# Regrouping of the Activation engine's steps for the last round of blocks after the edge loop, and removal of a buffer alias

A Trainium2 kernel in raw Bass, reviewed for correctness before it was run.

## The reference

~~~python
import numpy as np
import jax
import jax.numpy as jnp
def _softmax(x, axis=-1):
    return jax.nn.softmax(x, axis=axis)
def _gelu(x):
    return jax.nn.gelu(x, approximate=True)
def _silu(x):
    return jax.nn.silu(x)
def _sigmoid(x):
    return jax.nn.sigmoid(x)
def _layernorm(x, axis=-1, eps=1e-05):
    m = jnp.mean(x, axis=axis, keepdims=True)
    v = jnp.var(x, axis=axis, keepdims=True)
    return (x - m) / jnp.sqrt(v + eps)
def _scatter_add(tgt, idx, src, axis=0):
    return tgt.at[idx].add(src)
def _segment_sum(src, seg, n):
    return jax.ops.segment_sum(src, seg, n)
kernel_name = 'mk_gnn_ffn_d1_gnn_r8_a15924'
def setup_inputs(seed: int=0):
    np.random.seed(seed)
    _w = jnp.asarray
    def _rec_inputs():
        import jax
        import jax.numpy as jnp
        _gk = jax.random.key(seed)
        x = -0.0003713 + 1 * jax.random.normal(jax.random.fold_in(_gk, 1), (6250, 256), jnp.float32)
        src = jax.random.randint(jax.random.fold_in(_gk, 2), (100000,), 0, 6250, jnp.int32)
        dst = jnp.minimum((6250 * jax.random.uniform(jax.random.fold_in(_gk, 3), (100000,)) ** 2.0).astype(jnp.int32), 49999)
        _o = jnp.argsort(dst, stable=True)
        src = src[_o]
        dst = dst[_o]
        return (x, src, dst)
    x, src, dst = _rec_inputs()
    def _L0_gnn_setup():
        import jax, jax.numpy as jnp
        import numpy as np
        N_NODES = 6250
        N_EDGES = 100000
        D_IN = 256
        D_OUT = 256
        key = jax.random.key(seed)
        k_feat, k_src, k_dst, k_ws, k_wn, k_b = jax.random.split(key, 6)
        feat = jax.random.normal(k_feat, (N_NODES, D_IN), dtype=jnp.float32)
        src = jax.random.randint(k_src, (N_EDGES,), 0, N_NODES)
        dst = jax.random.randint(k_dst, (N_EDGES,), 0, N_NODES)
        scale = 1.0 / np.sqrt(D_IN)
        W_self = jax.random.normal(k_ws, (D_IN, D_OUT), dtype=jnp.float32) * scale
        W_neigh = jax.random.normal(k_wn, (D_IN, D_OUT), dtype=jnp.float32) * scale
        b = jnp.zeros((D_OUT,), dtype=jnp.float32)
        return {'feat': feat, 'W_self': W_self, 'W_neigh': W_neigh, 'b': b, 'src': src, 'dst': dst}
    _L0_gnn_all = _L0_gnn_setup()
    _L0_gnn_in = {k: v for k, v in _L0_gnn_all.items() if k in ('W_self', 'W_neigh', 'b')}
    del _L0_gnn_all
    def _L0_ffn_setup():
        import jax, jax.numpy as jnp
        import numpy as np
        E = 8
        K = 2
        D = 256
        H = 512
        DOUT = 256
        EPS = 1e-05
        key = jax.random.key(seed)
        ks = jax.random.split(key, 9)
        s = 0.02
        return {'x': jax.random.normal(ks[0], (4, 1024, D), jnp.float32), 'gamma': 1.0 + 0.05 * jax.random.normal(ks[1], (D,), jnp.float32), 'beta': 0.05 * jax.random.normal(ks[2], (D,), jnp.float32), 'Wr': 0.01 * jax.random.normal(ks[3], (D, E), jnp.float32), 'br': jnp.zeros((E,), jnp.float32), 'W1': s * jax.random.normal(ks[4], (E, D, H), jnp.float32), 'b1': s * jax.random.normal(ks[5], (E, H), jnp.float32), 'W2': s * jax.random.normal(ks[6], (E, H, DOUT), jnp.float32), 'b2': s * jax.random.normal(ks[7], (E, DOUT), jnp.float32)}
    _L0_ffn_all = _L0_ffn_setup()
    _L0_ffn_in = {k: v for k, v in _L0_ffn_all.items() if k in ('gamma', 'beta', 'Wr', 'br', 'W1', 'b1', 'W2', 'b2')}
    del _L0_ffn_all
    return {'x': x, 'src': src, 'dst': dst, 'L0_gnn_W_self': _L0_gnn_in['W_self'], 'L0_gnn_W_neigh': _L0_gnn_in['W_neigh'], 'L0_gnn_b': _L0_gnn_in['b'], 'L0_ffn_gamma': _L0_ffn_in['gamma'], 'L0_ffn_beta': _L0_ffn_in['beta'], 'L0_ffn_Wr': _L0_ffn_in['Wr'], 'L0_ffn_br': _L0_ffn_in['br'], 'L0_ffn_W1': _L0_ffn_in['W1'], 'L0_ffn_b1': _L0_ffn_in['b1'], 'L0_ffn_W2': _L0_ffn_in['W2'], 'L0_ffn_b2': _L0_ffn_in['b2']}
def reference(x, src, dst, L0_gnn_W_self, L0_gnn_W_neigh, L0_gnn_b, L0_ffn_gamma, L0_ffn_beta, L0_ffn_Wr, L0_ffn_br, L0_ffn_W1, L0_ffn_b1, L0_ffn_W2, L0_ffn_b2):
    import jax
    import jax.numpy as jnp
    def _L0_gnn_ref(feat, W_self, W_neigh, b, src, dst):
        import jax, jax.numpy as jnp
        import numpy as np
        N_NODES = 6250
        N_EDGES = 100000
        D_IN = 256
        D_OUT = 256
        n = feat.shape[0]
        msg = feat[src]
        agg = jax.ops.segment_sum(msg, dst, num_segments=n)
        deg = jax.ops.segment_sum(jnp.ones_like(dst, dtype=feat.dtype), dst, num_segments=n)
        h_neigh = agg / jnp.maximum(deg, 1.0)[:, None]
        out = feat @ W_self + h_neigh @ W_neigh + b
        return out
    def _L0_ffn_ref(x, gamma, beta, Wr, br, W1, b1, W2, b2):
        import jax, jax.numpy as jnp
        import numpy as np
        E = 8
        K = 2
        D = 256
        H = 512
        DOUT = 256
        EPS = 1e-05
        mu = jnp.mean(x, axis=-1, keepdims=True)
        var = jnp.mean(jnp.square(x - mu), axis=-1, keepdims=True)
        xn = (x - mu) * jax.lax.rsqrt(var + EPS) * gamma + beta
        logits = jnp.einsum('bsd,de->bse', xn, Wr) + br
        top_vals, top_idx = jax.lax.top_k(logits, K)
        w = jax.nn.softmax(top_vals, axis=-1)
        w_full = jnp.einsum('bsk,bske->bse', w, jax.nn.one_hot(top_idx, E, dtype=w.dtype))
        y = jnp.zeros(x.shape[:-1] + (DOUT,), x.dtype)
        for e in range(E):
            h = jax.nn.gelu(jnp.einsum('bsd,dh->bsh', xn, W1[e]) + b1[e], approximate=False)
            y_e = jnp.einsum('bsh,hd->bsd', h, W2[e]) + b2[e]
            y = y + y_e * w_full[..., e, None]
        return y
    x = x + _L0_gnn_ref(_layernorm(x, axis=-1), L0_gnn_W_self, L0_gnn_W_neigh, L0_gnn_b, src, dst)
    x = x + _L0_ffn_ref(_layernorm(x, axis=-1)[None], L0_ffn_gamma, L0_ffn_beta, L0_ffn_Wr, L0_ffn_br, L0_ffn_W1, L0_ffn_b1, L0_ffn_W2, L0_ffn_b2)[0]
    return x
_drawn_inputs = setup_inputs
def setup_inputs(seed=0):
    import zlib
    import numpy as np
    out = dict(_drawn_inputs(seed))
    spreads = {'L0_gnn_b': (0.0, 0.1), 'L0_ffn_br': (0.0, 0.1)}
    factors = {'L0_ffn_gamma': 8.0, 'L0_ffn_beta': 6.89, 'L0_ffn_b1': 8.0, 'L0_ffn_b2': 6.081}
    for name, (base, spread) in spreads.items():
        noise = np.random.default_rng([zlib.crc32(name.encode()), seed]).standard_normal(out[name].shape)
        drawn = base * np.exp(spread * noise) if base else spread * noise
        out[name] = jnp.asarray(drawn.astype(out[name].dtype))
    for name, factor in factors.items():
        out[name] = (out[name] * factor).astype(out[name].dtype)
    return out
~~~

## The kernel before

This version passed the check below.

Parts that the change does not touch are left out, as marked.

~~~python
from contextlib import ExitStack
import concourse.bass as bass
from concourse import mybir
P = 128
F32 = mybir.dt.float32
I32 = mybir.dt.int32
ALU = mybir.AluOpType
ACT = mybir.ActivationFunctionType
AX = mybir.AxisListType
EPS = 1e-5
GT = 4
GS = 4
LC = 7
XS = 3
LM = 7
LS = 4
LOWEST = -3.0e38
def build(nc, x, src, dst, w_self, w_neigh, b_gnn, gamma, beta, w_r, b_r, w1, b1, w2, b2, out):
    NP, D = x.shape
    NB = NP // P
    NT = src.shape[1]
    NG = NT // GT
    NI = NG // GS
    DK = D // P
    NE, _, H = w1.shape
    HK = H // P
    R = D + 2
    NJ = (2 * NP + NE * (P - 1)) // P
    LC_N = NB // LC
    assert NB % LC == 0 and NG % GS == 0 and NI == NB and NJ % XS == 0 and NB * NE <= 512
    table = nc.dram_tensor("feature_table", [NP, D], F32, kind="Internal").ap()
    rows_tab = nc.dram_tensor("expert_rows", [NP + P, R], F32, kind="Internal").ap()
    def load_values(engine, row, most, **check):
        return nc.values_load_multi_w_load_instructions(row, engines=[engine], min_val=0, max_val=most, **check)[1]
    unchecked = {"skip_runtime_bounds_check_because": "worked out on the chip from node numbers, within these bounds"}
    with ExitStack() as ctx:
        def sb(name, shape, dt=F32):
            return ctx.enter_context(nc.sbuf_tensor(name, shape, dt))
        def sem(name):
            return ctx.enter_context(nc.semaphore(name))
        bank = [ctx.enter_context(nc.psum_tensor(f"bank{i}", [P, 512], F32)) for i in range(8)]
        res = sb("res", [P, NB, D])
        w2_sb = res[:, :, :].rearrange("p b d -> p (b d)")[:, 0:HK * NE * D].rearrange("p (k e d) -> p k e d", k=HK, e=NE)
        feat = sb("feat", [P, NB, D])
        feat_flat = feat[:, :, :].rearrange("p b d -> p (b d)")
        w1_sb = feat_flat[:, 0:NE * DK * H].rearrange("p (k e h) -> p k e h", k=DK, e=NE)
        w1_of = [feat_flat[:, (NE + s) * DK * H:(NE + s + 1) * DK * H].rearrange("p (k h) -> p k h", k=DK) for s in range(XS)]
        assert (NE + XS) * DK * H <= NB * D
        b1_sb = sb("b1_sb", [P, NE, HK])
        agg = sb("agg", [P, NB + 1, R])
        ring = sb("ring", [P, GS * GT, R])
        pool_a = ring[:, :, :].rearrange("p a r -> p (a r)")
        onehot = sb("onehot", [P, GS, GT, P])
        onehot_flat = onehot[:, :, :, :].rearrange("p a b c -> p (a b c)")
        ws_sb = sb("ws_sb", [P, DK, D])
        wn_sb = sb("wn_sb", [P, DK, D])
        bg_sb = sb("bg_sb", [1, D])
        wr_sb = sb("wr_sb", [P, DK, NE])
        br_sb = sb("br_sb", [P, NE])
        gb_sb = sb("gb_sb", [P, 2, DK])
        ident = sb("ident", [P, P])
        upper = sb("upper", [P, P])
        ones = sb("ones", [P, P])
        zrow = sb("zrow", [P, 1, R])
        iota = sb("iota", [P, P])
        iota_p = sb("iota_p", [P, 1])
        node_no = sb("node_no", [P, NB])
        empty_no = sb("empty_no", [P, 1])
        src_sb = sb("src_sb", [P, NT + 3 * GT], I32)
        idx = sb("idx", [P, GS, GT], I32)
        dst_i = sb("dst_i", [P, NT], I32)
        inside = sb("inside", [P, NT])
        target_all = sb("target", [P, NT + 2 * GT])
        target = target_all[:, 0:NT]
        missed = sb("missed", [P, NT])
        base_i = sb("base_i", [P, NG], I32)
        block_i = sb("block_i", [1, NG], I32)
        in_first = sb("in_first", [P, NG])
        base_f = in_first[0:1, :]
        in_second = sb("in_second", [P, NG])
        n_missed = sb("n_missed", [P, 2])
        missed_i = sb("missed_i", [1, 1], I32)
        stats = sb("stats", [P, NB, 6])
        mv = sb("mv", [P, NB, 2])
        rstd = sb("rstd", [P, NB])
        nmr = sb("nmr", [P, NB])
        stage = sb("stage", [P, D])
        stage_f = sb("stage_f", [P, DK, P])
        experts = sb("experts", [1, NJ // XS, XS + 1], I32)
        BE = NB * NE
        assert 2 * BE <= NT
        def be(t, n):
            return t[:, n * BE:(n + 1) * BE].rearrange("p (b e) -> p b e", e=NE)
        edge_f = target
        logits, choice1 = be(inside, 0), be(inside, 1)
        choice2, work = be(target, 0), be(target, 1)
        both, total = be(missed, 0), be(missed, 1)
        incl = sb("incl", [P, NB, NE])
        incl_flat = incl[:, :, :].rearrange("p b e -> p (b e)")
        stats_flat = stats[:, :, :].rearrange("p b s -> p (b s)")
        dst_flat = dst_i[:, :].bitcast(F32)
        mean_rows = [dst_flat[:, c * D:(c + 1) * D] for c in range(2)]
        normal_rows = [missed[:, c * D:(c + 1) * D] for c in range(2)]
        mean_t = [a.rearrange("p (k t) -> p k t", k=DK) for a in (dst_flat[:, 2 * D:3 * D], incl_flat[:, 0:D])]
        normal_t = [a.rearrange("p (k t) -> p k t", k=DK) for a in (inside[:, BE:BE + D], stats_flat[:, 0:D])]
        nstats = [sb(f"nstats{c}", [P, 6]) for c in range(2)]
        nmv = [sb(f"nmv{c}", [P, 2]) for c in range(2)]
        nscale = [sb(f"nscale{c}", [P, 1]) for c in range(2)]
        nshift = [sb(f"nshift{c}", [P, 1]) for c in range(2)]
        ninv = [sb(f"ninv{c}", [P, 1]) for c in range(2)]
        rounds = sb("rounds", [1, NI + 1, 4], I32)
        upto = sb("upto", [1, NI + 1])
        fine = sb("fine", [1, 2])
        assert 3 * D <= NT and D <= BE and D <= 6 * NB
        v1 = stats_flat[:, 2 * NB:3 * NB]
        v2 = rstd
        i1 = stats_flat[:, 3 * NB:4 * NB]
        p1 = nmr
        p2 = sb("p2", [P, NB])
        slot_f = stats_flat[:, 0:2 * NB].rearrange("p (k b) -> p k b", k=2)
        slot_i = mv[:, :, :].rearrange("p b s -> p (b s)").bitcast(I32).rearrange("p (k b) -> p k b", k=2)
        part_i = base_i[:, 0:2 * NB].rearrange("p (k b) -> p k b", k=2)
        slot_row = stats_flat[:, 4 * NB:6 * NB]
        slot_tile = in_second[:, 0:2 * NB]
        signed_no = in_second[:, 2 * NB:4 * NB]
        tiles_i = sb("tiles_i", [P, NE], I32)
        tiles_f = sb("tiles_f", [P, NE])
        tiles_c = sb("tiles_c", [P, NE])
        offset = sb("offset", [P, NE])
        expert_f = in_first[0:1, 0:NJ]
        hots = [feat_flat[:, NE * DK * H + s * LM * P:NE * DK * H + (s + 1) * LM * P].rearrange("p (m c) -> p m c", m=LM)
                for s in range(LS)]
        behind_b2 = pool_a[:, NE * D:]
        picks = [t[:, n * LM * NJ:(n + 1) * LM * NJ].rearrange("p (m j) -> p m j", m=LM)
                 for n in range(LS // 2) for t in (behind_b2, onehot_flat)]
        steps_5 = 2 * NB // LM
        assert steps_5 * LM == 2 * NB and NE * DK * H + LS * LM * P <= NB * D and LS // 2 * LM * NJ <= GS * GT * P
        of_slot = target[:, 0:NJ]
        is_empty = target[:, NJ:2 * NJ]
        of_choice = inside[:, 0:2 * NJ].rearrange("p (j k) -> p j k", k=2)
        node_i = base_i[:, 0:NJ]
        b2_sb = pool_a[:, 0:NE * D].rearrange("p (e d) -> p e d", e=NE)
        behind = res[:, :, :].rearrange("p b d -> p (b d)")[:, HK * NE * D:]
        reach = behind[0:1, XS * (R + 2 * D):XS * (R + 2 * D) + NJ * NE].rearrange("p (j e) -> p j e", e=NE)
        row = [behind[:, s * R:(s + 1) * R] for s in range(XS)]
        y_out = [behind[:, XS * R + s * D:XS * R + (s + 1) * D] for s in range(XS)]
        xt = [behind[:, XS * (R + D) + s * D:XS * (R + D) + (s + 1) * D].rearrange("p (k t) -> p k t", k=DK) for s in range(XS)]
        weight = [sb(f"weight{s}", [P, 2]) for s in range(XS)]
        row_id = [sb(f"row_id{s}", [P, 1], I32) for s in range(XS)]
        add_id = [sb(f"add_id{s}", [P, 1], I32) for s in range(XS)]
        hid = [pool_a[:, NE * D + s * H:NE * D + (s + 1) * H].rearrange("p (k t) -> p k t", k=HK) for s in range(XS)]
        assert NE * D + max(XS * H, LS // 2 * LM * NJ) <= GS * GT * R and HK * NE * D + XS * (R + 2 * D) + NJ * NE <= NB * D
        assert 2 * NJ <= NT and NJ <= P
        small_in = sem("small_in")
        dst_in = sem("dst_in")
        src_in = sem("src_in")
        x_in = [sem(f"x_in{c}") for c in range(LC_N)]
        w2_in = sem("w2_in")
        w1_in = sem("w1_in")
        b2_in = sem("b2_in")
        consts = sem("consts")
        zeroed = sem("zeroed")
        agg_zero = sem("agg_zero")
        ring_ones = sem("ring_ones")
        var_ready = sem("var_ready")
        root_ready = sem("root_ready")
        stats_ready = sem("stats_ready")
        feat_ready = sem("feat_ready")
        table_out = sem("table_out")
        base_ready = sem("base_ready")
        base_bc = sem("base_bc")
        miss_sum = sem("miss_sum")
        miss_bc = sem("miss_bc")
        miss_ready = sem("miss_ready")
        rounds_ready = sem("rounds_ready")
        idx_ready = sem("idx_ready")
        gathered = [sem(f"gathered{q}") for q in range(GS)]
        hot_ready = sem("hot_ready")
        summed = [sem(f"summed{q}") for q in range(GS)]
        added = [sem(f"added{q}") for q in range(GS)]
        f_staged = sem("f_staged")
        f_turned = sem("f_turned")
        f_copied = sem("f_copied")
        f_product = sem("f_product")
        res_added = sem("res_added")
        m_idx = sem("m_idx")
        m_gathered = sem("m_gathered")
        m_hot = sem("m_hot")
        m_sum = sem("m_sum")
        m_add = sem("m_add")
        edges_done = sem("edges_done")
        deg_max, deg_inv, mean_set, mean_turned, mean_copied, neigh_done = (sem(n) for n in (
            "deg_max", "deg_inv", "mean_set", "mean_turned", "mean_copied", "neigh_done"))
        x1_done, xn_done, row_done, xn_turned, xn_copied, router_done, logit_done = (sem(n) for n in (
            "x1_done", "xn_done", "row_done", "xn_turned", "xn_copied", "router_done", "logit_done"))
        ln = [{n: sem(f"ln{k}_{n}") for n in ("stats", "mv", "var", "root", "scale", "shift", "out")} for k in range(2)]
        x1_out = sem("x1_out")
        chosen = sem("chosen")
        counted = sem("counted")
        rows_done = sem("rows_done")
        rows_out = sem("rows_out")
        hots_ready = [sem(f"hots_ready{s}") for s in range(LS)]
        picks_ready = [sem(f"picks_ready{s}") for s in range(LS)]
        picked = [sem(f"picked{s}") for s in range(LS)]
        lists_summed = sem("lists_summed")
        lists_ready = sem("lists_ready")
        id_set = sem("id_set")
        weight_set = sem("weight_set")
        row_in = [sem(f"row_in{s}") for s in range(XS)]
        row_free = sem("row_free")
        t_done = sem("t_done")
        xt_ready = sem("xt_ready")
        h_done = sem("h_done")
        w1_set = sem("w1_set")
        h_biased = sem("h_biased")
        gelu_done = sem("gelu_done")
        y_done = sem("y_done")
        y_ready = sem("y_ready")
        y_free = sem("y_free")
        y_biased = sem("y_biased")
        y_added = sem("y_added")
        chain = sem("chain")
        gate = sem("gate")
        gate_pe = sem("gate_pe")
        gate_act = sem("gate_act")
        gate_dve = sem("gate_dve")
        block = ctx.enter_context(nc.Block())
        def rows(t):
            return t.rearrange("(b p) d -> p b d", p=P)
        x_v, table_v, out_v = rows(x), rows(table), rows(out[0:NP, :])
        rows_v = rows(rows_tab[0:NP, :])
        def round_work(engine, i):
            first, count, first_before, count_before = load_values(
                engine, rounds[0:1, bass.ds(i, 1), :].rearrange("p o n -> p (o n)"), NB - 2)
            return (first, count), (first_before, count_before), first + count
        def beside(engine, blocks, *steps):
            first, count = blocks
            with engine.If(count == 1):
# ... lines 239 to 320 left out
                        pool.indirect_dma_start(ring[:, q * GT + t, 0:D], None, table,
                                                bass.IndirectOffsetOnAxis(idx[:, q, t:t + 1], 0)).then_inc(gathered[q], 16)
            pool.wait_ge(miss_ready, 1)
            pool.wait_ge(idx_ready, NG + GS - 1)
            n_miss = pool.value_load(missed_i[0:1, 0:1], min_val=0, max_val=NT * P)
            for q in range(GS):
                pool.wait_ge(summed[q], NI + 1)
            with pool.If(n_miss > 0):
                with pool.Fori(0, NT) as t:
                    pool.wait_ge(m_sum, NB * t + 1)
                    pool.tensor_copy(idx[:, 0, 0:1], src_sb[:, bass.ds(t, 1)]).then_inc(m_idx, 1)
                    pool.wait_ge(m_idx, t + 1)
                    pool.sem_inc(gate, 1)
                    pool.indirect_dma_start(ring[:, 0, 0:D], None, table,
                                            bass.IndirectOffsetOnAxis(idx[:, 0, 0:1], 0)).then_inc(m_gathered, 16)
            def copy_id(to, j, n):
                pool.tensor_copy(to[:, :], node_i[:, bass.ds(j, 1)]).then_inc(id_set, 1)
                pool.wait_ge(id_set, n)
                pool.sem_inc(gate, 1)
            def gather_rows(j, s, n):
                copy_id(row_id[s], j, n)
                pool.indirect_dma_start(row[s], None, rows_tab, bass.IndirectOffsetOnAxis(row_id[s][:, :], 0)).then_inc(row_in[s], 16)
            def add_rows(j, s, n):
                copy_id(add_id[s], j, n)
                pool.wait_ge(y_ready, j + 1)
                pool.sem_inc(gate, 1)
                pool.indirect_dma_start(out, bass.IndirectOffsetOnAxis(add_id[s][:, :], 0),
                                        y_out[s], None, compute_op=ALU.add).then_inc(y_added, 16)
            def added_before(j):
                pool.wait_ge(y_added, 16 * j)
                pool.sem_inc(y_free, 1)
            def pool_step(j, s, first=False):
                pool.wait_ge(row_free, j + 2)
                gather_rows(j + XS + 1, (s + 1) % XS, 2 * j + XS + 2)
                if not first:
                    added_before(j)
                add_rows(j, s, 2 * j + XS + 3)
            pool.wait_ge(lists_ready, 1)
            pool.wait_ge(rows_out, 16 * (LC_N + 1))
            pool.wait_ge(x1_out, 16 * (LC_N + 1))
            for j in range(XS):
                gather_rows(j, j, j + 1)
            pool.wait_ge(row_free, 1)
            gather_rows(XS, 0, XS + 1)
            for j in range(XS):
                pool_step(j, j, first=(j == 0))
            with pool.Fori(1, NJ // XS - 2) as i:
                for s in range(XS):
                    pool_step(XS * i + s, s)
            for j in range(NJ - 2 * XS, NJ - XS - 1):
                pool_step(j, j % XS)
            for j in range(NJ - XS - 1, NJ):
                added_before(j)
                add_rows(j, j % XS, NJ + 1 + j)
            pool.wait_ge(y_added, 16 * NJ)
        @block.scalar
        def _(act):
            def root(lo, hi, n):
                act.wait_ge(var_ready, n)
                act.activation(rstd[:, lo:hi], rstd[:, lo:hi], ACT.Sqrt).then_inc(root_ready, 1)
            act.sem_inc(f_copied, 1)
            act.sem_inc(row_done, 1)
            act.sem_inc(mean_copied, 1)
            for c in range(LC_N):
                root(c * LC, (c + 1) * LC, c + 1)
                act.wait_ge(stats_ready, c + 1)
                for b in range(c * LC, (c + 1) * LC):
                    act.activation(feat[:, b, :], res[:, b, :], ACT.Identity, bias=nmr[:, b:b + 1],
                                   scale=rstd[:, b:b + 1]).then_inc(feat_ready, 1)
            act.wait_ge(feat_ready, NB)
            act.wait_ge(src_in, 16)
            def mean(blocks):
                for b, c in blocks:
                    act.wait_ge(deg_inv, b + 1)
                    act.sem_inc(gate_act, 1)
                    act.activation(mean_rows[c], agg[:, bass.ds(b, 1), 0:D], ACT.Copy, scale=ninv[c][:, 0:1]).then_inc(mean_set, 1)
            def mean_transposed(blocks):
                act.wait_ge(mean_turned, blocks[-1][0] + 1)
                for b, c in blocks:
                    act.copy(mean_t[c], bank[5][:, c * D:(c + 1) * D].rearrange("p (k t) -> p k t", k=DK)).then_inc(mean_copied, 1)
            def normal(k, blocks):
                if k == 1:
                    act.wait_ge(row_done, blocks[0][0] + 1)
                for b, c in blocks:
                    act.wait_ge(ln[k]["var"], b + 1)
                    act.activation(nscale[c][:, :], nscale[c][:, :], ACT.Sqrt).then_inc(ln[k]["root"], 1)
                for b, c in blocks:
                    act.wait_ge(ln[k]["shift"], b + 1)
                    act.sem_inc(gate_act, 1)
                    if k == 0:
                        act.activation(agg[:, bass.ds(b, 1), 0:D], res[:, bass.ds(b, 1), :], ACT.Identity,
                                       bias=nshift[c][:, 0:1], scale=nscale[c][:, 0:1]).then_inc(ln[0]["out"], 1)
                    else:
                        act.activation(normal_rows[c], agg[:, bass.ds(b, 1), 0:D], ACT.Identity, bias=nshift[c][:, 0:1],
                                       scale=nscale[c][:, 0:1]).then_inc(xn_done, 1)
            def normal_transposed(blocks):
                act.wait_ge(xn_turned, blocks[-1][0] + 1)
                for b, c in blocks:
                    for k in range(DK):
                        last = act.activation(normal_t[c][:, k, :], bank[7][:, c * D + k * P:c * D + (k + 1) * P], ACT.Identity,
                                              bias=gb_sb[:, 1, k:k + 1], scale=gb_sb[:, 0, k:k + 1])
                    last.then_inc(xn_copied, 1)
                for b, c in blocks:
                    act.activation(agg[:, bass.ds(b, 1), 0:D], normal_rows[c], ACT.Copy).then_inc(row_done, 1)
            def normal_0(blocks):
                normal(0, blocks)
            def normal_1(blocks):
                normal(1, blocks)
            def stage_idx(i, q):
                act.wait_ge(summed[q], i + 1)
                act.copy(idx[:, q, :], src_sb[:, bass.ds(i * GS * GT + q * GT, GT)]).then_inc(idx_ready, 1)
            act.wait_ge(consts, 8)
            stage_idx(0, 0)
            stage_idx(0, 1)
            stage_idx(0, 2)
            act.wait_ge(rounds_ready, 1)
            last_work = round_work(mybir.EngineType.Activation, NI)
            with act.Fori(0, NI) as i:
                now, before, begun = round_work(mybir.EngineType.Activation, i)
                for q in range(GS):
                    stage_idx(i + (q + 3) // GS, (q + 3) % GS)
                    if q == 0:
                        act.wait_ge(f_turned, i + 1)
                        act.copy(stage[:, :], feat[:, bass.ds(i, 1), :]).then_inc(f_staged, 1)
                        beside(act, now, mean)
                        beside(act, before, normal_1)
                    if q == 1:
                        beside(act, now, mean_transposed)
                    if q == 2:
                        act.wait_ge(f_turned, i + 2)
                        act.wait_ge(f_product, i + 1)
                        act.copy(stage_f[:, :, :], bank[4][:, 0:D].rearrange("p (k t) -> p k t", k=DK)).then_inc(f_copied, 1)
                        beside(act, before, normal_transposed)
                        beside(act, now, normal_0)
            now, before, begun = last_work
            beside(act, now, mean)
            beside(act, before, normal_1)
            beside(act, now, mean_transposed)
            beside(act, before, normal_transposed)
            beside(act, now, normal_0, normal_1, normal_transposed)
            rest(act, now[0], mean, mean_transposed, normal_0, normal_1, normal_transposed)
            act.wait_ge(chosen, 1)
            act.activation(p2[:, :], v2[:, :], ACT.Exp).then_inc(chosen, 1)
            def sign_picks(i, s):
                act.wait_ge(hots_ready[s], i + 1)
                act.sem_inc(gate_act, 1)
                for m in range(LM):
                    last = act.activation(picks[s][:, m, :], picks[s][:, m, :], ACT.Copy,
                                          scale=signed_no[:, bass.ds(LM * LS * i + LM * s + m, 1)])
                last.then_inc(picks_ready[s], 1)
            lists_steps(act, sign_picks)
            act.wait_ge(w1_in, 16 * (DK + 1))
            act.wait_ge(lists_ready, 1)
            def set_w1(j, s, e):
                if not isinstance(j, int) or j >= XS:
                    act.wait_ge(h_done, j - XS + 1)
                act.sem_inc(gate_act, 1)
                act.copy(w1_of[s], w1_sb[:, :, bass.ds(e, 1), :].rearrange("p k o h -> p k (o h)")).then_inc(w1_set, 1)
            def gelu(j, s):
                act.wait_ge(h_biased, j + 1)
                act.activation(hid[s], hid[s], ACT.Gelu).then_inc(gelu_done, 1)
            def act_experts(i):
                return load_values(mybir.EngineType.Activation, experts[0:1, bass.ds(i, 1), :].rearrange("p o s -> p (o s)"),
                                   NE - 1, **unchecked)
            e = act_experts(0)
            for j in range(XS):
                set_w1(j, j, e[j + 1])
            with act.Fori(1, NJ // XS) as i:
                e = act_experts(i)
                for s in range(XS):
                    gelu(XS * (i - 1) + s, s)
                    set_w1(XS * i + s, s, e[s + 1])
            for j in range(NJ - XS, NJ):
                gelu(j, j % XS)
        @block.tensor
        def _(pe):
            for s in (*picked, *summed, f_turned, f_product, m_sum, neigh_done):
                pe.sem_inc(s, 1)
            pe.wait_ge(consts, 7)
            pe.wait_ge(base_ready, 1)
            pe.matmul(bank[6][:, 0:NG], ones[0:1, :], base_f, start=True, stop=True).then_inc(base_bc, 1)
            pe.wait_ge(miss_sum, 1)
            pe.matmul(bank[7][0:1, 0:1], n_missed[:, 0:1], ones[:, 0:1], start=True, stop=True).then_inc(miss_bc, 1)
            pe.wait_ge(small_in, 16 * 7)
            pe.wait_ge(ring_ones, 1)
            def turn(to, block):
                for k in range(DK):
                    last = pe.transpose(to[:, k * P:(k + 1) * P], block[:, k * P:(k + 1) * P], ident[:, :])
                return last
            def product(to, turned, weights):
                for k in range(DK):
                    last = pe.matmul(to, turned[:, k, :], weights[:, k, :], start=(k == 0), stop=(k == DK - 1))
                return last
            def turn_mean(read, blocks):
                pe.wait_ge(logit_done, read + 1)
                for b, c in blocks:
                    pe.wait_ge(mean_set, b + 1)
                    turn(bank[5][:, c * D:(c + 1) * D], mean_rows[c]).then_inc(mean_turned, 1)
            def neighbours(blocks):
                for b, c in blocks:
                    pe.wait_ge(mean_copied, b + 2)
                    product(bank[6][:, c * D:(c + 1) * D], mean_t[c], wn_sb).then_inc(neigh_done, 1)
            def turn_normal(blocks):
                for b, c in blocks:
                    pe.wait_ge(xn_done, b + 1)
                    turn(bank[7][:, c * D:(c + 1) * D], normal_rows[c]).then_inc(xn_turned, 1)
            def router(begun, blocks):
                pe.wait_ge(mean_copied, begun + 1)
                for b, c in blocks:
                    pe.wait_ge(xn_copied, b + 1)
                    product(bank[5][:, c * NE:(c + 1) * NE], normal_t[c], wr_sb).then_inc(router_done, 1)
            pe.wait_ge(rounds_ready, 1)
            last_work = round_work(mybir.EngineType.PE, NI)
            with pe.Fori(0, NI) as i:
                now, before, begun = round_work(mybir.EngineType.PE, i)
                for q in range(GS):
                    pe.wait_ge(hot_ready, GS * i + q + 1)
                    pe.wait_ge(gathered[q], 16 * GT * (i + 1))
                    pe.wait_ge(added[q], i + 1)
                    for t in range(GT):
                        last = pe.matmul(bank[q][:, 0:D + 1], onehot[:, q, t, :], ring[:, q * GT + t, 0:D + 1],
                                         start=(t == 0), stop=(t == GT - 1))
                    last.then_inc(summed[q], 1)
                    if q == 1:
                        pe.wait_ge(f_staged, i + 1)
                        pe.wait_ge(f_copied, i + 1)
                        pe.wait_ge(res_added, i + 1)
                        turn(bank[4], stage).then_inc(f_turned, 1)
                        beside(pe, now, lambda blocks: turn_mean(before[0], blocks))
                    if q == 2:
                        beside(pe, now, neighbours)
                        beside(pe, before, turn_normal)
                    if q == 3:
                        pe.wait_ge(f_copied, i + 2)
                        for k in range(DK):
                            pe.matmul(bank[4][:, D:2 * D], stage_f[:, k, :], ws_sb[:, k, :], start=(k == 0), stop=False)
                        pe.matmul(bank[4][:, D:2 * D], ones[0:1, :], bg_sb[:, :], start=False, stop=True).then_inc(f_product, 1)
                        beside(pe, before, lambda blocks: router(begun, blocks))
            pe.wait_ge(miss_ready, 1)
            n_miss = pe.value_load(missed_i[0:1, 0:1], min_val=0, max_val=NT * P)
            with pe.If(n_miss > 0):
                with pe.Fori(0, NT) as t:
                    pe.wait_ge(m_gathered, 16 * (t + 1))
                    pe.sem_inc(gate_pe, 1)
                    with pe.Fori(0, NB) as w:
                        pe.wait_ge(m_hot, NB * t + w + 1)
                        pe.wait_ge(m_add, NB * t + w + 1)
                        pe.matmul(bank[0][:, 0:D + 1], onehot[:, 0, 0, :], ring[:, 0, 0:D + 1],
                                  start=True, stop=True).then_inc(m_sum, 1)
            now, before, begun = last_work
            beside(pe, now, lambda blocks: turn_mean(before[0], blocks), neighbours)
            beside(pe, before, turn_normal, lambda blocks: router(begun, blocks))
            beside(pe, now, turn_normal, lambda blocks: router(begun, blocks))
            rest(pe, now[0], lambda blocks: turn_mean(blocks[0][0], blocks), neighbours, turn_normal, lambda blocks: router(blocks[-1][0] + 1, blocks))
            pe.wait_ge(chosen, 3)
            pe.matmul(bank[6][:, 0:BE], upper[:, :], missed[:, 0:BE], start=True, stop=True).then_inc(counted, 1)
            pe.matmul(bank[7][:, 0:BE], ones[:, :], missed[:, 0:BE], start=True, stop=True).then_inc(counted, 1)
            def zeros_product(**flags):
                return pe.matmul(bank[4][:, 0:NJ], zrow[:, 0, 0:P], iota[:, 0:NJ], **flags)
            pe.wait_ge(zeroed, 1)
            zeros_product(start=True, stop=False)
            def place(i, s):
                pe.wait_ge(picks_ready[s], i + 1)
                for m in range(LM):
                    last = pe.matmul(bank[4][:, 0:NJ], hots[s][:, m, :], picks[s][:, m, :], start=False, stop=False)
                last.then_inc(picked[s], 1)
            lists_steps(pe, place)
            zeros_product(start=False, stop=True).then_inc(lists_summed, 1)
            pe.wait_ge(lists_ready, 1)
            pe.wait_ge(w1_in, 16 * (DK + 1))
            pe.wait_ge(w2_in, 16 * HK)
            pe.wait_ge(b2_in, 16)
            def turn_rows(j, n, s):
                pe.wait_ge(row_in[s], 16 * (n + 1))
# ... lines 595 to 637 left out
        def _(dve):
# ... lines 639 to 668 left out
            link(dve.tensor_scalar(missed[:, :], inside[:, :], 0.0, None, ALU.is_ge))
            link(dve.tensor_scalar(target, inside[:, :], float(P), None, ALU.is_lt))
            link(dve.tensor_tensor(inside[:, :], missed[:, :], target, ALU.mult))
            link(dve.tensor_scalar(target, inside[:, :], -1.0, 1.0, ALU.mult, ALU.add))
            link(dve.tensor_reduce(n_missed[:, 0:1], target, AX.X, ALU.add))
            down = onehot_flat[0:1, 0:NG]
            link(dve.memset(down, 0.0))
            link(dve.tensor_tensor(down[:, 1:NG], base_i[0:1, 1:NG], base_i[0:1, 0:NG - 1], ALU.is_lt))
            link(dve.tensor_reduce(fine[:, 0:1], down, AX.X, ALU.add))
            dve.tensor_tensor(n_missed[0:1, 0:1], n_missed[0:1, 0:1], fine[:, 0:1], ALU.add).then_inc(miss_sum, 1)
            link(dve.scalar_tensor_tensor(out=missed[:, :], in0=dst_i[:, :], scalar=1.0, in1=target,
                                          op0=ALU.add, op1=ALU.mult))
            link(dve.tensor_scalar(missed[:, :], missed[:, :], -1.0, None, ALU.add))
            link(dve.tensor_scalar(dst_i[:, :], dst_i[:, :], P - 1, None, ALU.bitwise_and))
            link(dve.scalar_tensor_tensor(out=target, in0=dst_i[:, :], scalar=1.0, in1=inside[:, :],
                                          op0=ALU.add, op1=ALU.mult))
            link(dve.tensor_scalar(target, target, -1.0, None, ALU.add))
            link(dve.tensor_scalar(block_i[:, :], base_i[0:1, :], 7, None, ALU.arith_shift_right))
            link(dve.tensor_scalar(base_i[:, :], base_i[:, :], P - 1, None, ALU.bitwise_and))
# ... lines 688 to 774 left out
            with dve.Fori(0, NI) as i:
                blocks = load_values(mybir.EngineType.DVE, block_i[0:1, bass.ds(i * GS, GS)], NB - 1, **unchecked)
                now, before, begun = round_work(mybir.EngineType.DVE, i)
                for q in range(GS):
                    one_hots(i + (q + 2) // GS, (q + 2) % GS)
                    add_sums(i, q, blocks[q])
                    if q == 0:
                        beside(dve, now, degrees)
                        beside(dve, before, second_moments)
                    if q == 2:
                        beside(dve, now, x1_sums)
                    if q == 3:
                        beside(dve, before, add_router_bias)
                dve.wait_ge(f_product, i + 2)
                r = res[:, bass.ds(i, 1), :].rearrange("p o d -> p (o d)")
# ... lines 790 to 806 left out
            dve.wait_ge(res_added, NB + 1)
            now, before, begun = last_work
            beside(dve, now, degrees)
            beside(dve, before, second_moments)
            beside(dve, now, x1_sums)
            beside(dve, before, add_router_bias)
            beside(dve, now, second_moments, add_router_bias)
            rest(dve, now[0], degrees, x1_sums, second_moments, add_router_bias)
            dve.wait_ge(logit_done, NB + 1)
            def over_e(t):
# ... lines 817 to 949 left out
def kernel(x, src, dst, L0_gnn_W_self, L0_gnn_W_neigh, L0_gnn_b, L0_ffn_gamma, L0_ffn_beta, L0_ffn_Wr, L0_ffn_br,
# ... lines 951 to 973 left out
    for name, a in arrays.items():
        a = np.ascontiguousarray(a)
        feeds[f"in_{name}"] = a
        args[name] = nc.dram_tensor(f"in_{name}", a.shape, mybir.dt.from_np(a.dtype), kind="ExternalInput").ap()
    out = nc.dram_tensor("out", (n_pad + P, d), F32, kind="ExternalOutput").ap()
# ... lines 979 to 982 left out
~~~

## The change

After the edge loop, the Activation engine finishes the blocks of the last round (`now`) and of the round before it (`before`). The new version completes the neighbour mean of `now`, scaling and then copying its transpose, in one `beside` call. It then normalises and transposes `before` in a second call. Four `beside` calls become two, in the order in which the tensor engine already consumes the results, and an alias no longer needed is dropped.

~~~diff
--- before.py
+++ after.py
@@ -90,9 +90,8 @@
         BE = NB * NE
         assert 2 * BE <= NT
         def be(t, n):
             return t[:, n * BE:(n + 1) * BE].rearrange("p (b e) -> p b e", e=NE)
-        edge_f = target
         logits, choice1 = be(inside, 0), be(inside, 1)
         choice2, work = be(target, 0), be(target, 1)
         both, total = be(missed, 0), be(missed, 1)
         incl = sb("incl", [P, NB, NE])
@@ -452,12 +451,10 @@
                         act.copy(stage_f[:, :, :], bank[4][:, 0:D].rearrange("p (k t) -> p k t", k=DK)).then_inc(f_copied, 1)
                         beside(act, before, normal_transposed)
                         beside(act, now, normal_0)
             now, before, begun = last_work
-            beside(act, now, mean)
-            beside(act, before, normal_1)
-            beside(act, now, mean_transposed)
-            beside(act, before, normal_transposed)
+            beside(act, now, mean, mean_transposed)
+            beside(act, before, normal_1, normal_transposed)
             beside(act, now, normal_0, normal_1, normal_transposed)
             rest(act, now[0], mean, mean_transposed, normal_0, normal_1, normal_transposed)
             act.wait_ge(chosen, 1)
             act.activation(p2[:, :], v2[:, :], ACT.Exp).then_inc(chosen, 1)
~~~

## The check

The check is the build for the chip, then a run in the instruction-level simulator with its race detector on. The run must end, and the outputs must be finite and agree with the reference within bounds. The ways it can end:

A. it passes
B. a data race: two accesses to the same memory (SBUF, PSUM or DRAM) that nothing orders, a PSUM bank conflict among them
C. a semaphore race: a wait that different increments can meet, or an increment or clear that is not ordered with a wait and can change what the wait sees
D. deadlock or hang: instructions wait on each other for ever, whether the build finds the cycle, the simulator stops, or the run times out
E. NaN or inf turns up in an output or on the way
F. wrong values: finite, but they differ from the reference by more than the check allows
G. a read of memory that was never written or still holds another tile's data, or an access out of bounds
H. the build refuses the kernel: no space, an operand or instruction that the hardware rules do not allow, or a check of the builder such as low-precision accumulation
I. the chip stops the program with an error

## The review, before the run

The only executed change is ACT's program order after `act.Fori(0, NI)`. Before, it was mean(now), normal_1(before), mean_transposed(now), normal_transposed(before). Now mean_transposed(now) precedes normal_1(before). The step bodies and increments are unchanged, so semaphore totals are too.

**Deadlock, the first risk.** ACT now blocks in `act.wait_ge(mean_turned, blocks[-1][0] + 1)` before issuing the square roots for `before`.
- PE's epilogue starts with `beside(pe, now, lambda blocks: turn_mean(before[0], blocks), neighbours)`. `turn_mean` needs `mean_set`, already given by mean(now), and `logit_done >= before[0] + 1`.
- `logit_done` ends at NB + 1 (`dve.wait_ge(logit_done, NB + 1)`), so it carries one initial increment. The wait therefore covers only blocks below `before[0]`. Those were handled by `add_router_bias` on `before` at q == 3 of the loop, so nothing is needed from normal_1(before).
- mean(now) needs `deg_inv`. DVE issues `degrees` on `now` before `second_moments` on `before`, so DVE cannot be stuck waiting for a late root first.
- DVE then waits in `second_moments` for ACT's root. ACT reaches it after degrees → mean → turn_mean → mean_transposed, a chain without a cycle.
- PE's `neighbours` waits `mean_copied >= b + 2`; with the initial increment this is block b's own copy, now issued earlier. `turn_normal` on `before` follows and waits for `xn_done`, which ACT supplies next. ACT's new order is exactly PE's order.
- `router(begun, blocks)` waits `mean_copied >= begun + 1` and `xn_copied`; both arrive.
- x1_sums(now) on DVE may wait for normal_0(now), which ACT reaches after normal_transposed(before). That needs only turn_normal(before), which does not depend on x1_sums(now).
- The miss loops on PE, Pool and DVE precede these epilogues and need nothing from ACT's moved steps.

**PSUM.** The Trainium skill's PSUM page forbids two engines on one bank and quadrant at once.
- Bank 5: the DVE logit reads of earlier blocks are closed by `logit_done`. ACT reads only after both transposes, because it waits for the last block. `router` reuses the bank only after all of `now` is copied.
- Bank 6: `neighbours` can now run during second_moments(before). Its earlier readers, the x1_sums of the previous round, are ordered through normal_0's waits on `ln[0]["var"]` and `ln[0]["shift"]` in the loop, which precede these `mean_copied` increments in ACT's order. They never relied on normal_1(before).
- Bank 7: ACT reads after `xn_turned`; PE's next turn waits for a later `xn_done`.

**SBUF.**
- `mean_t[c]`: the previous `neighbours` reads precede turn_mean in PE's order, and `mean_turned` carries that to ACT.
- `mean_rows[c]`: the earlier PE read is covered by the preceding `mean_turned` wait.
- `normal_rows[c]`: normal_1 still waits `row_done >= blocks[0][0] + 1`, and each `row_done` follows an `xn_turned` wait.
- `normal_t[c]`: a new `xn_turned` comes after PE's earlier `router`.
- `nscale[c]` and `nshift[c]`: the order normal_0(last loop round), normal_1(before), normal_0(now) is kept, so the DVE handshakes see the same sequence.
- mean_transposed and normal_1 share no buffer: one writes `dst_flat[:, 2D:3D]` and `incl`, the other `missed[:, 0:2D]` and `nscale[c]`.

**Counts of 0, 1 and 2.** The regrouped steps keep the same guards. Passing several steps to `beside` is already done in `beside(act, now, normal_0, normal_1, normal_transposed)`, and PE already groups by `now` and `before`. For two blocks, mean issues both rows and mean_transposed waits for both, as `rest` already lists them.

**Semaphore races.** `mean_set`, `mean_copied`, `xn_done`, `xn_copied` and `row_done` keep ACT as the only engine shown incrementing them, in ascending block order.

**Build and numerics.** Arithmetic, shapes and activation functions are the same. `edge_f = target` is deleted. No shown line uses `edge_f`, and the shown edge arithmetic names `target` directly, but parts of the DVE program are hidden; a leftover use would be a NameError at build. That alias deserves the least trust, followed by hidden waits inside `second_moments`.

Chances: A 0.89, B 0.03, C 0.01, D 0.03, E 0.003, F 0.01, G 0.005, H 0.02, I 0.002.
Forecast: A

## The result

The version failed with a data race.

~~~text
RaceCondition: Single-core race (core 0)
WRITE(nscale0) without proper synchronization with prior op READ(nscale0) which is Activation instruction #773, but this WRITE is only synchronized with Activation instructions through #772.
Prior Instruction I-1048 : ACT Activation out=[dt.float32@missed_set:[[784, 128], [1, 256]]] in=[dt.float32@agg_set:R[Activation_tmp_1046][[12900, 128], [1, 256]], dt.float32@nshift0_set:[[1, 128], [1, 1]], dt.float32@nscale0_set:[[1, 128], [1, 1]], 0] func=ActivationFunctionType.Identity  update:S[xn_done]++1
Current Instruction I-3487 : DVE TensorScalarPtr wait:S[ln0_mv]>=R[DVE_tmp_3472] out=[dt.float32@nscale0_set:[[1, 128], [1, 1]]] in=[dt.float32@nmv0_set+1:[[2, 128], [1, 1]], 0.00001] op0=AluOpType.add reverse0=False op1=AluOpType.bypass reverse1=False apply_transpose=False is_tensor_scalar_addr=False is_scalar_tensor_tensor=False is_tensor_tensor_scan=False negate_second_output=False  update:S[ln0_var]++1
~~~

## The repair

A later version passed the same check. Against the failing version:

~~~diff
--- before.py
+++ after.py
@@ -446,20 +446,22 @@
                     if q == 1:
                         beside(act, now, mean_transposed)
                     if q == 2:
                         act.wait_ge(f_turned, i + 2)
                         act.wait_ge(f_product, i + 1)
                         act.copy(stage_f[:, :, :], bank[4][:, 0:D].rearrange("p (k t) -> p k t", k=DK)).then_inc(f_copied, 1)
                         beside(act, before, normal_transposed)
                         beside(act, now, normal_0)
             now, before, begun = last_work
-            beside(act, now, mean, mean_transposed)
-            beside(act, before, normal_1, normal_transposed)
+            beside(act, now, mean)
+            beside(act, before, normal_1)
+            beside(act, now, mean_transposed)
+            beside(act, before, normal_transposed)
             beside(act, now, normal_0, normal_1, normal_transposed)
             rest(act, now[0], mean, mean_transposed, normal_0, normal_1, normal_transposed)
             act.wait_ge(chosen, 1)
             act.activation(p2[:, :], v2[:, :], ACT.Exp).then_inc(chosen, 1)
             def sign_picks(i, s):
                 act.wait_ge(hots_ready[s], i + 1)
                 act.sem_inc(gate_act, 1)
                 for m in range(LM):
                     last = act.activation(picks[s][:, m, :], picks[s][:, m, :], ACT.Copy,
~~~

## Why

The fault is the new order of two calls on ACT after the edge loop: `beside(act, now, mean, mean_transposed)` now comes before `beside(act, before, normal_1, normal_transposed)`.

**The two accesses.** The tool's prior instruction reads `nscale0`, reads `agg`, writes `missed` and increments `xn_done`. That is the final activation of `normal(1, ...)` for c = 0, whose output is `normal_rows[0]`, a slice of `missed`. The current instruction is a DVE write of `nscale0` that increments `ln0_var`. It puts variance plus epsilon into the buffer for the next layer-norm step, which is `normal_0`. `nscale[c]` is therefore shared by `normal_1` of `before` and `normal_0` of `now`.

**What ordered them before.** In the old order ACT issued `normal_1(before)` and then `mean_transposed(now)`, whose `act.copy(mean_t[c], ...)` increments `mean_copied`. PE's `neighbours` waits on `mean_copied`, then increments `neigh_done`. DVE's `x1_sums(now)` consumes that product and goes on to the `ln0` work. Its body is left out above, so its wait on `neigh_done` and the order of its steps are inferred. ACT runs in order, so a signal from the copy also proved that the earlier read was complete. Nothing mentions `nscale` on that path; only ACT's program order tied the read to it. The loop keeps the same order: `normal_1` at q == 0, `mean_transposed` at q == 1.

**The numbers.** Count ACT's data instructions only, with NB = NI = 49.
- Setup gives 7 roots, 49 normalisations and 3 index copies: 59.
- Each loop trip gives 4 index copies and 2 staging copies: 294, so 353 in all.
- A block takes 9 in all: `mean` 1, `mean_transposed` 1, `normal_0` 2, `normal_1` 2, `normal_transposed` 3.

Suppose `before` and `now` hold two blocks each and nothing is left for `rest`. Then 45 finished blocks give 405, reaching 758, and the two `before` blocks have had four each, reaching 766. The new order then gives:
- #767–768 `mean(now)`
- #769–770 `mean_transposed(now)`
- #771–772 the two square roots of `normal_1(before)`
- #773 the read of `nscale0` for c = 0

The last thing DVE had learnt from ACT is the second `ln1` root, #772. That matches the message exactly: "only synchronized with Activation instructions through #772". In the old order the c = 0 read would be #771 and the copies #773–774, so the `neigh_done` chain covers the read.

After its read ACT signals `xn_done`. Only PE's `turn_normal` is shown waiting for that, and it comes after `neighbours` in PE's order. So `xn_done` cannot lie behind the `neigh_done` that releases `x1_sums(now)`.

**The repair.** It restores the four calls, putting `normal_1(before)` back ahead of `mean_transposed(now)`. This is a cure: the copy's increment again follows the read in ACT's order, so the chain to the DVE write is real. `normal_transposed(before)` must still come after `mean_transposed(now)`, because its wait on `xn_turned` needs `turn_normal`, which PE reaches only after `neighbours`. The removal of `edge_f` has nothing to do with the fault: the repair leaves it deleted and passes.

**Not settled.** The split into two and two blocks is the reading that fits the number, not a printed fact. The same race on `nscale1` is likely, but only the first one was reported.

## On a chip

It could do harm: the Trainium skill's architecture overview says that engines run in parallel and that unsynchronised access to the same memory is a real hazard. If the DVE write landed first, ACT would scale a block of `before` with the variance plus epsilon of a block of `now`, giving finite but wrong rows. DVE has other work before that write, and no run above shows how often the timing would allow it.

## The review in hindsight

The review went wrong at: "`nscale[c]` and `nshift[c]`: the order normal_0(last loop round), normal_1(before), normal_0(now) is kept, so the DVE handshakes see the same sequence." It assumed that an unchanged order among ACT's own users of the buffer settles the matter. The hazard lies between ACT's read and DVE's next write, and the order that counts is between that read and whichever ACT increment DVE relies on before writing.

The body of `x1_sums` is left out, but visible lines gave the warning. The reading activation in `normal_1` itself increments only `xn_done`; PE waits for that in `turn_normal`, after `neighbours`. So the `neigh_done` of `now` cannot cover the read once `mean_transposed` is moved ahead of `normal_1`. The `ln[1]` root comes before the read and does not cover it either.

"mean_transposed and normal_1 share no buffer" is true, but it looked at operands and not at what `mean_copied` implied about earlier ACT work. The deadlock analysis was sound, and `edge_f`, named as deserving the least trust, was harmless.

## What to carry to other kernels

When steps on one in-order engine are reordered, list for each moved increment every earlier read or write that it silently vouches for, not only the buffer it was written for. For each scratch buffer shared by two pipeline stages, find the next writer on the other engine and name the completion increment, attached to the last read itself or to a later engine instruction behind it (a sequencer-only `sem_inc` counts only behind a wait or an explicit drain that covers the read), that reaches that writer before it writes. An unchanged order of the buffer's users on one engine does not prove this.
